# A change to a kernel

A Trainium2 kernel in raw Bass. Each change is traced through the code before it is run; then its result is given, and at the end why.

## The inputs

From the reference program:

~~~python
kernel_name = 'mk_flamingo_gated_d2_seqx_r2_8e8914'
~~~

The reference program's inputs, by name, type and shape:

~~~text
x: float32 [2, 2048, 512]
ctx_1024: float32 [2, 154, 512]
mask_Bx1xSxS2_ik1: int32 [2, 1, 2048, 154]
g_xattn: float32 [2]
g_ffn: float32 [2]
L0_xattn_wq: float32 [512, 512]
L0_xattn_wk: float32 [512, 512]
L0_xattn_wv: float32 [512, 512]
L0_xattn_wo: float32 [512, 512]
L0_xattn_bq: float32 [512]
L0_xattn_bk: float32 [512]
L0_xattn_bv: float32 [512]
L0_xattn_bo: float32 [512]
L0_ffn_gate_w: float32 [512, 64]
L0_ffn_shared_gate_w: float32 [512, 1]
L0_ffn_shared_gate_up_w: float32 [512, 2048]
L0_ffn_shared_down_w: float32 [1024, 512]
L0_ffn_expert_gate_up_w: float32 [64, 512, 512]
L0_ffn_expert_down_w: float32 [64, 256, 512]
L1_xattn_wq: float32 [512, 512]
L1_xattn_wk: float32 [512, 512]
L1_xattn_wv: float32 [512, 512]
L1_ffn_W_Q: float32 [512, 512]
L1_ffn_W_K: float32 [512, 512]
L1_ffn_W_O: float32 [512, 512]
L1_ffn_W_inv: float32 [512, 512]
L1_ffn_V_fwd: float32 [8, 512, 64]
L1_ffn_W_fwd: float32 [8, 512, 64]
L1_ffn_U_fwd: float32 [8, 512, 64]
L1_ffn_b_fwd: float32 [8, 512]
L1_ffn_V_inv: float32 [8, 512, 64]
L1_ffn_W_inv_exp: float32 [8, 512, 64]
L1_ffn_U_inv: float32 [8, 512, 64]
L1_ffn_b_inv: float32 [8, 512]
L1_ffn_router_w1: float32 [512, 512]
L1_ffn_router_b1: float32 [512]
L1_ffn_router_w2: float32 [8, 512]
L1_ffn_router_b2: float32 [8]
L1_ffn_alpha_bi: float32 []
L1_ffn_expert_bias: float32 [8]
~~~

## The kernel

This version passes the check below. Parts that the changes do not touch are left out, as marked.

~~~python
from contextlib import ExitStack
from itertools import count
import concourse.bass as bass
from concourse import mybir
F32, F16, BF16 = mybir.dt.float32, mybir.dt.float16, mybir.dt.bfloat16
U32, I32 = mybir.dt.uint32, mybir.dt.int32
ALU, ACT = mybir.AluOpType, mybir.ActivationFunctionType
AX = mybir.AxisListType
P = 128
D = 512
KT = D // P
BATCH, SEQ, CTX = 2, 2048, 154
T = BATCH * SEQ
BLK = 512
TPB = BLK // P
NBB = SEQ // BLK
NB = BATCH * NBB
HEADS, HD = 16, 32
HH = HEADS // 2
REM = CTX - P
HG = P // HD
E, TOPK, CAP = 64, 8, 256
SLOTS = E * CAP
EI = 256
IS = 1024
FB = IS // P
RH, KE, RR = 512, 8, 64
KR = KE * RR
WS = 256.0
# ... lines 30 to 32 left out
def semaphores(nc, ctx, tag, names):
    return {n: ctx.enter_context(nc.semaphore(f"{tag}_{n}")) for n in names.split()}
def sync_clear(nc, s):
    for sem in s.values():
# ... lines 37 to 44 left out
def sync_rows(nc, x, src, b, landed):
# ... lines 46 to 59 stand in the diff
        self.rstd = sb("rstd", [P, TPB], F32)
# ... lines 61 to 67 stand in the diff
        sync_rows(self.nc, self.block(b), src, b, self.s[f"x_in{b % self.nx}"])
    def vector_stats(self, b, half=None):
        v, s, x = self.nc.vector, self.s, self.block(b)
        if half != 1:
            v.wait_ge(*self.landed(b))
# ... lines 73 to 81 left out
    def scalar_deviation(self, b):
        a, s = self.nc.scalar, self.s
        a.wait_ge(s["mv"], b + 1)
        a.activation(self.sd[:, :], self.mv[:, :, 1], ACT.Sqrt, bias=self.K.eps[:, 0:1]).then_inc(s["sd"], 1)
    def vector_rstd(self, b):
        v, s = self.nc.vector, self.s
        v.wait_ge(s["sd"], b + 1)
        v.reciprocal(self.rstd[:, :], self.sd[:, :]).then_inc(s["rstd"], 1)
    def vector_z(self, n):
        v, s = self.nc.vector, self.s
        b, t = divmod(n, TPB)
        v.wait_ge(s["rstd"], b + 1)
        if n >= 2:
            v.wait_ge(s["lo"], n - 1)
        v.tensor_scalar(self.z[n % 2][:, :], self.block(b)[:, t, :], self.mv[:, t, 0:1], self.rstd[:, t:t + 1],
                        ALU.subtract, ALU.mult).then_inc(s["z"], 1)
    def scalar_high(self, n):
        a, s = self.nc.scalar, self.s
        a.wait_ge(s["z"], n + 1)
        if n >= self.nzs:
            a.wait_ge(s["turned"], n - self.nzs + 1)
        a.copy(self.zs[n % self.nzs][:, 0, :], self.z[n % 2][:, :]).then_inc(s["hi"], 1)
    def vector_low(self, n):
        v, s = self.nc.vector, self.s
        v.wait_ge(s["hi"], n + 1)
        zs = self.zs[n % self.nzs]
        v.tensor_tensor(zs[:, 1, :], self.z[n % 2][:, :], zs[:, 0, :], ALU.subtract).then_inc(s["lo"], 1)
    def halves_in(self, bank):
        return bank[:, :].bitcast(F16).rearrange("p (h k n) -> p h k n", h=2, k=KT)
    def tensor_turn(self, n, bank):
        t_, s = self.nc.tensor, self.s
        t_.wait_ge(s["lo"], n + 1)
        out = self.halves_in(bank)
        for h in range(2):
            for k in range(KT):
                mm = t_.transpose(out[:, h, k, :], self.zs[n % self.nzs][:, h, k * P:(k + 1) * P], self.K.id16[:, :])
        mm.then_inc(s["turned"], 1)
    def turn_out(self, n):
        return self.s["odd" if n % 2 else "even"], n // 2 + 1
    def tile_out(self, n):
        return self.turned(n // TPB)[:, :, :, (n % TPB) * P:(n % TPB + 1) * P]
    def scalar_turned(self, n, bank):
        a, s = self.nc.scalar, self.s
        a.wait_ge(s["turned"], n + 1)
        a.copy(self.tile_out(n), self.halves_in(bank)).then_inc(s["even"], 1)
    def vector_turned(self, n, bank):
        v, s = self.nc.vector, self.s
        v.wait_ge(s["turned"], n + 1)
        v.tensor_copy(self.tile_out(n), self.halves_in(bank)).then_inc(s["odd"], 1)
    def tensor_block(self, b):
        self.nc.tensor.wait_ge(self.s["even"], 2 * b + 2)
        self.nc.tensor.wait_ge(self.s["odd"], 2 * b + 2)
def place(h):
    return (h % HG) * (HH // HG) + h // HG
class Consts:
    def __init__(self, nc, ctx):
# ... lines 138 to 149 stand in the diff
                                    pattern=[[-1, P]], channel_multiplier=1).then_inc(s["eye"], 1)
# ... lines 151 to 155 left out
        def scalar():
            nc.scalar.wait_ge(s["gates_in0"], 16)
            nc.scalar.wait_ge(s["gates_in1"], 16)
            nc.scalar.activation(K.tg[:, :], K.gates[:, :], ACT.Tanh).then_inc(s["tanh"], 1)
# ... lines 160 to 171 left out
AT_SEMS = (Norm.SEMS + " w_in wk_in wv_in wo_in bias_in kbias_in mask_in kctx_in0 kctx_in1 rctx_in0 rctx_in1"
# ... lines 173 to 185 stand in the diff
            self.KTn = [sb(f"KT{g}", [P, KT, CTX]) for g in range(BATCH)]
            self.V, self.VR = [sb(f"V{g}", [P, D]) for g in range(BATCH)], [sb(f"VR{g}", [P, KT, P]) for g in range(BATCH)]
# ... lines 188 to 233 left out
        to = dict(wq=(self.wq32, "w_in"), wk=(self.wk, "wk_in"), wv=(self.wv, "wv_in"))
# ... lines 235 to 240 left out
    def sync_ahead(self, before):
# ... lines 242 to 252 left out
        e.wait_ge(*before.added)
        self.sync_first()
    def sync_first(self):
# ... lines 256 to 262 stand in the diff
    UPB = 2 * TPB
    UNITS = NB * UPB
# ... lines 265 to 267 left out
    NS = 3 if L0 else 2
    NP = 2 if L0 else 3
    behind = lag + (2 if L0 else 1)
    with ExitStack() as ctx:
        sb = lambda n, s_, d: ctx.enter_context(nc.sbuf_tensor(f"{tag}_{n}", s_, d))
        ps = lambda n, s_: ctx.enter_context(nc.psum_tensor(f"{tag}_{n}", s_, F32))
        gen = [ps(f"g{i}", [P, 512]) for i in range(4)]
        if L0:
# ... lines 276 to 288 stand in the diff
        mx, sm = ([sb(f"{n}{i}", [P, HH], F32) for i in range(3)] for n in ("mx", "sm"))
# ... lines 290 to 297 left out
            ctxb = (sb("ctx", [P, KT, CTX + P], F32), oT[:, :, :, :].bitcast(F32).rearrange("p h k n -> p (h k) n")
                    .rearrange("p (k a) n -> p k (a n)", a=2))
        else:
# ... lines 301 to 303 left out
            ctxb = A.ctxb
        kctx, rctx = [c[:, :, 0:CTX] for c in ctxb], [c[:, :, CTX:CTX + P] for c in ctxb]
# ... lines 306 to 312 stand in the diff
            if b == 0:
# ... lines 314 to 324 left out
                if L0:
                    at(-1, "biases", 0, 0)
                    at(-1, "split", 1, 0)
                    at(3, "keys", 1, 0)
                    for i, m in enumerate((0, 1, 4, 5)):
# ... lines 330 to 336 stand in the diff
            if b:
                for i in range(2 if L0 else 3):
                    at(max(n + turns[0] - early - (2 if L0 or b < 3 else 4) + i, 0), "stats", b, i)
            for t in range(TPB):
# ... lines 341 to 348 stand in the diff
                for gi in range(2):
                    at(n + VALS[2 * u + gi], "values", b, (u, gi))
            for t in range(TPB):
# ... lines 352 to 362 stand in the diff
            return s["p_vec"], (3 - by_scalar) * i + part - by_scalar + 1
# ... lines 364 to 373 left out
        def tensor():
# ... lines 375 to 377 left out
            def bank(key, freed):
                i = next(turns) % len(gen)
                if free[i]:
                    e.wait_ge(*free[i])
                bank_of[key], free[i] = gen[i], freed
                return gen[i]
# ... lines 384 to 389 left out
            def keys(g):
# ... lines 391 to 393 left out
                for m in range(KT):
                    out = bank(("k", g, m), (s["k_out"], KT * g + m + 1))
                    for i in range(KT):
                        mm = e.matmul(out[:, 0:CTX], wk[:, i, m * P:(m + 1) * P], kctx[g][:, i, :],
                                      start=(i == 0), stop=(i == KT - 1))
# ... lines 399 to 406 stand in the diff
                        if B == 0:
                            e.wait_ge(s["w_lo"], 1)
                    out = bank(("q", B, k), (s["q_out"], KT * B + k + 1))
                    split3(nc, out[:, :], lambda h, i: wq[:, h, i, k * P:(k + 1) * P],
                           lambda h, i: nrm.turned(B)[:, h, i, :], range(KT)).then_inc(s["q_mm"], 1)
# ... lines 412 to 455 left out
            for n in range(STEPS):
# ... lines 457 to 481 left out
                if 0 <= i < UNITS:
                    keys_turned(i, HH, 2)
# ... lines 484 to 508 stand in the diff
                        e.wait_ge(s["s_mm"], UPB * (B - 1))
                    src_ = bank_of["q", B, k]
# ... lines 511 to 517 left out
                elif what == "values":
# ... lines 519 to 525 left out
                    to = oT[:, 0, 2 * u + gi, :] if L0 else oF[:, 2 * u + gi, :]
# ... lines 527 to 532 stand in the diff
                e.wait_ge(s["neg"], 2 * i + part + 1)
# ... lines 534 to 539 left out
                for h in range(HG):
                    k = HG * part + h
                    to = sc[i % NS][:, k, :] if L0 else prob[i % NP][:, :].rearrange("p (n k) -> p k n", k=HH)[:, k, 0:CTX]
# ... lines 543 to 554 left out
            for n in range(STEPS):
# ... lines 556 to 562 left out
                for what in plan[n]:
                    piece(*what)
# ... lines 565 to 580 stand in the diff
                    e.scalar_tensor_tensor(to[:, 1, :, :], (A.x[3] if B else A.wq32)[:, :, :], WS, to[:, 0, :, :], ALU.mult,
                                           ALU.subtract).then_inc(s["w_lo"], 1)
                elif what == "biases":
                    e.wait_ge(s["bias_in"], 48)
# ... lines 585 to 597 stand in the diff
                        e.wait_ge(s["mask_in"], 16 * (B + 1))
# ... lines 599 to 601 left out
                    elif k == 1:
                        e.wait_ge(s["lim_got"], B + 1)
                        e.tensor_scalar(l[:, :, :], l[:, :, :], 1e30, -1e30, ALU.mult, ALU.add).then_inc(s["lim_wide"], 1)
# ... lines 605 to 623 left out
                elif what == "values" and L0:
# ... lines 625 to 629 left out
                    e.tensor_tensor(oT[:, 1, 2 * u + gi, :], bank_of["o", n][:, :], oT[:, 0, 2 * u + gi, :],
# ... lines 631 to 636 stand in the diff
                    e.wait_ge(s["x_bias"], n + 1)
                    e.scalar_tensor_tensor(x[:, k, :], bank_of["f", n][:, :], K.tgw[:, 0:1], x[:, k, :], ALU.mult, ALU.add
# ... lines 639 to 714 left out
# ... lines 715 to 720 stand in the diff
# ... lines 721 to 756 left out
        def sync():
            e = nc.sync
            def piece(what, B, k):
                if what == "load":
                    if B >= NX:
                        e.wait_ge(*A.stored(B - NX))
                    elif B == 1:
                        e.wait_ge(s["w_lo"], 1)
                    elif B == (4 if L0 else 2):
                        e.wait_ge(s["k_mm"], KT * BATCH)
                    elif B == 3 and L0:
# ... lines 768 to 773 stand in the diff
                        mask(B)
                elif what == "finish" and k == TPB - 1:
# ... lines 776 to 783 left out
            if L0:
# ... lines 785 to 794 left out
                e.dma_start(A.x[3][:, :, :], A.weights_of("wo")).then_inc(s["wo_in"], 16)
# ... lines 796 to 804 left out
# ... lines 805 to 830 stand in the diff
    def stored(self, b):
        return stored(self.s, len(self.x), b)
# ... lines 833 to 835 left out
def shared_and_route(nc, K, H, before, dst, zrows, ids, X):
    I, s, src, scat = H.I, H.s, H.src, H.scat
    NX = len(H.x)
    with ExitStack() as ctx:
        sb = lambda n, s_, d: ctx.enter_context(nc.sbuf_tensor(f"sh_{n}", s_, d))
        ps = lambda n, s_: ctx.enter_context(nc.psum_tensor(f"sh_{n}", s_, F32))
# ... lines 842 to 851 stand in the diff
        tri, ones = sb("tri", [P, P], BF16), sb("ones", [P, P], BF16)
# ... lines 853 to 865 left out
# ... lines 866 to 873 stand in the diff
        bank_of = {}
        def tensor():
# ... lines 876 to 878 left out
            def bank(key, freed):
                i = next(turns) % 3
                if free[i]:
                    e.wait_ge(*free[i])
                bank_of[key], free[i] = gen[i], freed
                return gen[i]
            def turn(n):
                nrm.tensor_turn(n, bank(("turn", n), nrm.turn_out(n)))
# ... lines 887 to 897 left out
            def positions(b):
# ... lines 899 to 903 left out
                for t in range(TPB):
                    e.matmul(pos[:, t, :], ones[:, :], tallyb[:, :], start=True, stop=False)
                    for t2 in range(t):
# ... lines 907 to 914 stand in the diff
# ... lines 915 to 918 left out
                    for j in range(2):
                        o = f % 4 * P
                        if b == 0 and f % 4 == 0:
                            e.wait_ge(s["w_lo"], 3 if f == 0 else 5)
# ... lines 923 to 927 left out
                    if b + 1 < NB and 0 <= f - look(b) - 2 < TPB:
                        turn((b + 1) * TPB + f - look(b) - 2)
# ... lines 930 to 936 stand in the diff
                    second = lambda ks, first, last: split3(
# ... lines 938 to 952 left out
# ... lines 953 to 960 stand in the diff
                if n % 2 == 0:
                    if b >= 2:
                        e.wait_ge(s["gu_mm"], FB * (b - 1))
                    nrm.scalar_turned(n, bank_of["turn", n])
            def choose(b):
                e.wait_ge(s["lg_sub"], b + 1)
                e.activation(ex[:, :, :], ex[:, :, :], ACT.Exp, scale=1.0 / WS).then_inc(s["ex_out"], 1)
                e.activation(sg[b % 2][:, :], LG[:, :, E], ACT.Exp, scale=-1.0 / WS).then_inc(s["sg_out"], 1)
            def split(n):
# ... lines 970 to 983 stand in the diff
                for f in range(FB):
# ... lines 985 to 990 left out
                    e.activation(silu[k % 2][:, :], gu[k % 2][:, 0, :], ACT.Silu, scale=1.0 / WS).then_inc(s["silu"], 1)
# ... lines 992 to 1005 left out
        def vector():
            e = nc.vector
            own = s["own"]
            def turned(n):
                b = n // TPB
                if n % 2:
                    if b >= 2:
                        e.wait_ge(s["gu_mm"], FB * (b - 1))
                    nrm.vector_turned(n, bank_of["turn", n])
# ... lines 1015 to 1059 left out
            def own_slots(b, part):
# ... lines 1061 to 1081 left out
                e.tensor_scalar(tokf[:, :], tokf[:, :], float(BLK), None, ALU.add).then_inc(own, 1)
                e.wait_ge(own, next(own_steps))
            def split(n):
# ... lines 1085 to 1101 stand in the diff
            e.memset(ones[:, :], 1.0)
# ... lines 1103 to 1107 left out
            e.wait_ge(own, next(own_steps))
            e.tensor_copy(empty.rearrange("p (n a) -> p n a", a=2)[:, :, 0], sloti[:, :]).then_inc(s["cleared"], 1)
# ... lines 1110 to 1155 left out
        def gpsimd():
# ... lines 1157 to 1165 left out
            for b in range(NB):
                e.wait_ge(s["route"], b + 1)
                first, last = {0: (7, FB), 1: (5, FB), NB - 1: (1, FB - 1)}.get(b, (1, FB))
# ... lines 1169 to 1174 left out
                for i, pace in enumerate(paces):
                    e.wait_ge(*pace)
                    for r in range(n * i // len(paces), n * (i + 1) // len(paces)):
                        t, j = divmod(r, TOPK)
                        e.indirect_dma_start(ids, bass.IndirectOffsetOnAxis(slotu[b % 2][:, t, j:j + 1], 0),
                                             pair[b % 2][:, t, j, :], None, bounds_check=SLOTS - 1, oob_is_err=False
# ... lines 1181 to 1195 stand in the diff
                keep_rows(t)
            e.wait_ge(s["cleared"], 1)
            e.dma_start(ids.rearrange("(p n) a -> p (n a)", p=P), empty).then_inc(s["ids_in"], 16)
            e.wait_ge(s["w_lo"], 1)
            H.sync_piece(4)
            e.wait_ge(s["w_lo"], 3)
# ... lines 1202 to 1210 left out
            for b in range(NB):
# ... lines 1212 to 1216 left out
                else:
                    X.sync_ahead(H, ids)
# ... lines 1219 to 1226 stand in the diff
        gpsimd()
# ... lines 1228 to 1231 left out
class Experts:
    NS = CAP // P
    NG = NS * 4
    def __init__(self, nc, ctx, K, I, ring, s, sems):
        sb = lambda n, s_, d: ctx.enter_context(nc.sbuf_tensor(f"ex_{n}", s_, d))
        self.nc, self.I, self.s, self.K = nc, I, s, K
        self.rows = sb("rows", [P, P, 2], F32)
        self.to, self.idxu, self.wt = (sb("to", [P, E * self.NS], U32), sb("idxu", [P, E * self.NS], U32),
                                       sb("wt", [P, E * self.NS], F32))
# ... lines 1241 to 1243 left out
        self.xgot = [sems.enter_context(nc.semaphore(f"ex_x{i}")) for i in range(self.NG)]
        self.st1 = [ring[i] for i in (4, 1, 3)]
        self.st2 = [ring[0][:, 0:2, :], ring[0][:, 2:4, :], ring[2][:, 0:2, :]]
# ... lines 1247 to 1253 left out
        self.nc.tensor.wait_ge(self.s["ids_in"], 16)
        for a, bank in enumerate(banks):
# ... lines 1256 to 1290 left out
    def sync_ahead(self, before, ids):
        for x in range(3):
            self.nc.sync.wait_ge(*before.stored(3 + x))
            self.sync_first(x)
        self.nc.sync.wait_ge(*before.stored(6))
        for x in range(2):
            self.sync_second(x)
        before.sync_scattered()
        self.nc.sync.dma_start(self.rows[:, :, :], ids.rearrange("(r n) a -> r n a", r=P)).then_inc(self.s["ids_in"], 16)
def experts(nc, K, X, before, zrows, dst, outer, A):
    I, s = X.I, X.s
    NS, NG = X.NS, X.NG
# ... lines 1303 to 1305 left out
        sb = lambda n, s_, d: ctx.enter_context(nc.sbuf_tensor(f"ex_{n}", s_, d))
# ... lines 1307 to 1313 left out
        to, wt, xg, xgot = X.to, X.wt, X.xg, X.xgot
# ... lines 1315 to 1380 left out
            def turned(x):
                e.wait_ge(s["x_mm"], NS * x + 1)
                if x >= 2:
                    e.wait_ge(s["up_mm"], x - 1)
                e.copy(xT[x % 2][:, :, :, 0:P], halves(tr[0])).then_inc(s["x_act"], 1)
# ... lines 1386 to 1419 left out
            def turned(x):
                e.wait_ge(s["x_mm"], NS * x + 2)
                if x >= 2:
                    e.wait_ge(s["up_mm"], x - 1)
                e.tensor_copy(xT[x % 2][:, :, :, P:2 * P], halves(tr[1])).then_inc(s["x_vec"], 1)
# ... lines 1425 to 1491 left out
FE_SEMS = (Norm.SEMS + " st0 st1 st2 w_in0 w_in1 w_in2 w_hi w_lo small_in c_mm c_hi c_lo sel iota"
           " own scan cz_hi cz_lo h_mm h_out r_mm r_out lg_mm lg lg_sub r_ex wr wt_mm wt_hi wt_lo p_mm c_out t"
# ... lines 1494 to 1503 stand in the diff
    def wide(self, n):
        return P if self.MAPS[n] == "bT" else D
# ... lines 1506 to 1508 left out
    def scalar_split(self, n, half, home):
        a, s, w, ks = self.nc.scalar, self.s, self.wide(n), slice(2 * half, 2 * half + 2)
        a.wait_ge(s[f"w_in{n % 3}"], 16 * (n // 3 + 1))
        a.activation(home[:, 0, ks, 0:w], self.stage[n % 3][:, ks, 0:w], ACT.Copy, scale=WS).then_inc(s["w_hi"], 1)
# ... lines 1513 to 1519 left out
    def vector_split(self, n, half, home):
        v, s, w, ks = self.nc.vector, self.s, self.wide(n), slice(2 * half, 2 * half + 2)
        v.wait_ge(s["w_hi"], 2 * n + half + 1)
        v.scalar_tensor_tensor(home[:, 1, ks, 0:w], self.stage[n % 3][:, ks, 0:w], WS, home[:, 0, ks, 0:w],
                               ALU.mult, ALU.subtract).then_inc(s["w_lo"], 1)
    def sync_ahead(self, before):
        for n in range(3):
            self.nc.sync.wait_ge(*before.stored(3 + n))
            self.sync_map(n)
        self.nc.sync.wait_ge(*before.stored(6))
        sync_rows(self.nc, self.x[0], self.src, 0, self.s["x_in0"])
def fused_experts(nc, K, F, before, dst):
    I, s, src = F.I, F.s, F.src
    PS = 1.0 / 64.0
    NX = 3
    NJ = 2 * KR // P
    QD = 32
    WR = 3 * QD
    with ExitStack() as ctx:
        sb = lambda n, s_, d: ctx.enter_context(nc.sbuf_tensor(f"fe_{n}", s_, d))
# ... lines 1540 to 1552 stand in the diff
        rT, fold = sb("rT", [P, BLK], F32), sb("fold", [P, 2 * KE], F32)
# ... lines 1554 to 1564 left out
        wq, wk, inv, inv_q, inv_k = *nrm.zT, czs[1], prodT[:, :, 0:KT, :], prodT[:, :, KT:NJ, :]
# ... lines 1566 to 1575 left out
        bank_of = {}
# ... lines 1577 to 1580 left out
            def bank(key, freed):
                i = next(turns) % 2
                if free[i]:
                    e.wait_ge(*free[i])
                bank_of[key], free[i] = gen[i], freed
                return gen[i]
            def turn(n):
                nrm.tensor_turn(n, bank(("turn", n), nrm.turn_out(n)))
# ... lines 1589 to 1705 left out
            def turned(n):
                b = n // TPB
                if n % 2 == 0:
                    if b >= 2:
                        e.wait_ge(s["p_mm"], NJ * (b - 1))
                    nrm.scalar_turned(n, bank_of["turn", n])
# ... lines 1712 to 1817 left out
            def turned(n):
                b = n // TPB
                if n % 2:
                    if b >= 2:
                        e.wait_ge(s["p_mm"], NJ * (b - 1))
                    nrm.vector_turned(n, bank_of["turn", n])
# ... lines 1824 to 2003 left out
def program(nc, I, out):
    scratch = lambda n, s, d: nc.dram_tensor(n, s, d, kind="Internal").ap()
    x1, x3, xp = scratch("x1", (T, D), F32), scratch("x3", (T, D), F32), scratch("xp", (T + SLOTS, D), F32)
    zrows, ids = scratch("zrows", (T, 2 * D), F16), scratch("ids", (SLOTS, 2), F32)
# ... lines 2008 to 2035 stand in the diff
# ... lines 2036 to 2066 left out
    I = {n: nc.dram_tensor(n, v.shape, mybir.dt.from_np(v.dtype), kind="ExternalInput").ap()
         for n, v in arrays.items()}
# ... lines 2069 to 2072 left out
~~~

## The check

Each version is built for the chip and then run in the instruction-level simulator with its race detector on. The run must end, and the outputs must be finite and agree with the reference within bounds. A version can fail by a data race, a semaphore race, a deadlock, NaN or inf, wrong values, a read of memory that it has not written, or a refusal by the build. The simulator fills memory that was never written with NaN and refuses most reads of bytes that still belong to an earlier tile.

## Change 1, to the kernel above

~~~diff
--- before.py
+++ after.py
@@ -46,14 +46,22 @@
     nc.sync.dma_start(x[:, :, :], src[b * BLK:(b + 1) * BLK, :].rearrange("(t p) d -> p t d", p=P)).then_inc(landed, 16)
 def stored(s, nx, b):
     return s[f"st{b % nx}"], 16 * (b // nx + 1)
+class Homes:
+    def __init__(self, nc, ctx):
+        sb = lambda n, shape, d: ctx.enter_context(nc.sbuf_tensor(f"hm_{n}", shape, d))
+        self.z = [sb(f"z{i}", [P, D], F32) for i in range(2)]
+        self.zs = [sb(f"zs{i}", [P, 2, D], F16) for i in range(4)]
+        self.zT = sb("zT", [P, 2, KT, BLK], F16)
+        self.w = sb("w", [P, 2, KT, D], F16)
+        self.q = sb("q", [P, KT, BLK], F32)
+        self.q16 = self.q[:, :, :].bitcast(F16).rearrange("p k (h n) -> p h k n", h=2)
+        self.gates32, self.gates = sb("wgt32", [P, KT, E + 1], F32), sb("wgt", [P, 2, KT, E + 1], F16)
 class Norm:
     SEMS = "x_in0 x_in1 x_in2 x_in3 x_in4 stat mv sd rstd z hi lo turned even odd"
-    def __init__(self, nc, ctx, tag, s, K, x, nturned=2, nzs=2, zT0=None):
+    def __init__(self, nc, ctx, tag, s, K, x, homes):
         sb = lambda n, shape, d: ctx.enter_context(nc.sbuf_tensor(f"{tag}_{n}", shape, d))
-        self.nc, self.s, self.K, self.x, self.nx, self.nturned, self.nzs = nc, s, K, x, len(x), nturned, nzs
-        self.z = [sb(f"z{i}", [P, D], F32) for i in range(2)]
-        self.zs = [sb(f"zs{i}", [P, 2, D], F16) for i in range(nzs)]
-        self.zT = [zT0 if zT0 and i == 0 else sb(f"zT{i}", [P, 2, KT, BLK], F16) for i in range(nturned)]
+        self.nc, self.s, self.K, self.x, self.nx, self.nzs = nc, s, K, x, len(x), len(homes.zs)
+        self.z, self.zs, self.zT = homes.z, homes.zs, [homes.zT]
         self.stats = sb("stats", [P, TPB, 6], F32)
         self.mv = sb("mv", [P, TPB, 2], F32)
         self.sd = sb("sd", [P, TPB], F32)
@@ -61,7 +69,7 @@
     def block(self, b):
         return self.x[b % self.nx]
     def turned(self, b):
-        return self.zT[b % self.nturned]
+        return self.zT[b % len(self.zT)]
     def landed(self, b):
         return self.s[f"x_in{b % self.nx}"], 16 * (b // self.nx + 1)
     def sync_load(self, b, src):
@@ -138,12 +146,10 @@
         sb = lambda n, s, d: ctx.enter_context(nc.sbuf_tensor(n, s, d))
         self.id32, self.id16, self.eps = sb("id32", [P, P], F32), sb("id16", [P, P], F16), sb("eps", [P, 1], F32)
         self.gates, self.tg, self.tgw = sb("gates", [P, 4], F32), sb("tg", [P, 4], F32), sb("tgw", [P, 4], F32)
-        self.idle = sb("idle", [P, 2], F32)
 def constants(nc, K, I, sync_ahead):
     with ExitStack() as own:
         s = semaphores(nc, own, "k", "zero eye gates_in0 gates_in1 tanh")
         def gpsimd():
-            nc.gpsimd.memset(K.idle[:, :], 0.0)
             nc.gpsimd.memset(K.id32[:, :], 0.0).then_inc(s["zero"], 1)
             nc.gpsimd.wait_ge(s["zero"], 1)
             nc.gpsimd.affine_select(out=K.id32[:, :], in_=K.id32[:, :], compare_op=ALU.not_equal, fill=1.0, base=0,
@@ -173,13 +179,13 @@
            " st0 st1 st2 st3 st4 w_hi w_lo bias blank own k_mm k_out v_mm v_out q_mm q_out s_mm clip neg expd rsum prob"
            " p_mm p_act p_vec o_mm o_hi o_lo f_mm f_out x_out x_bias lim_got lim_wide")
 class Attention:
-    def __init__(self, nc, ctx, I, layer, ring, s, src, wv=None, wq=None):
+    def __init__(self, nc, ctx, I, layer, ring, s, src, homes, wv=None):
         self.nc, self.I, self.layer, self.s, self.src = nc, I, layer, s, src
         sb = lambda n, s_: ctx.enter_context(nc.sbuf_tensor(f"at{layer}_{n}", s_, F32))
         self.x = [ring[i] for i in ((1, 0, 2, 3, 4) if layer == 0 else (0, 4, 1, 3, 2))]
         self.wq32 = self.x[1]
         self.wk = self.x[2 if layer else 4]
-        self.wv, self.wq = wv if layer else sb("wv", [P, KT, D]), wq
+        self.wv, self.wq, self.homes = wv if layer else sb("wv", [P, KT, D]), homes.w, homes
         if layer:
             self.ctxb = [self.x[g][:, :, 0:CTX + P] for g in (3, 4)]
             self.mine = sb("mine", [P, HG])
@@ -256,7 +262,7 @@
         sync_rows(self.nc, self.x[0], self.src, 0, self.s["x_in0"])
     def stored(self, b):
         return stored(self.s, len(self.x), b)
-def attention(nc, K, A, dst, sync_ahead, maps_ahead=None):
+def attention(nc, K, A, dst, sync_ahead, rows_ahead=None, maps_ahead=None):
     I, layer, src, s = A.I, A.layer, A.src, A.s
     L0 = layer == 0
     tag = f"at{layer}"
@@ -276,13 +282,12 @@
             S = ps("S", [P, HH, 256])
         Sh = ([S[:, HG * i:HG * i + HG, :] for i in range(2)] if L0 else
               [maps_ahead.gen[:, :, :].rearrange("p b (k n) -> p (b k) n", n=256), ps("S", [P, HG, 256])[:, :, :]])
-        nrm = Norm(nc, ctx, tag, s, K, A.x, nturned=1, nzs=4)
-        wq = sb("wq", [P, 2, KT, D], F16) if L0 else A.wq
-        wk, wv = A.wk, A.wv
+        nrm = Norm(nc, ctx, tag, s, K, A.x, A.homes)
+        wq, wk, wv = A.wq, A.wk, A.wv
         KTn = [sb(f"KT{g}", [P, KT, CTX], F32) for g in range(BATCH)] if L0 else A.KTn
         V = [sb(f"V{g}", [P, D], F32) for g in range(BATCH)] if L0 else A.V
         VR = [sb(f"VR{g}", [P, KT, P], F32) for g in range(BATCH)] if L0 else A.VR
-        qT = [sb(f"qT{i}", [P, KT, BLK], F32) for i in range(2)]
+        qT = [A.homes.q, sb("qT1", [P, KT, BLK], F32)]
         sc = [sb(f"s{i}", [P, HH if L0 else HG, CTX], F32) for i in range(NS)]
         prob = [sb(f"p{i}", [P, HH * (P + HD)], F32) for i in range(NP)]
         pT = [sb(f"pT{i}", [P, HH + 2, BLK], F32) for i in range(2)]
@@ -306,7 +311,7 @@
         TURNS = ((-10, -10, -9, -9), (-7, -6, -5, -4) if L0 else (-8, -7, -4, -3))
         VALS, FIN = ((7, 8, 11, 12), (13, 13, 14, 14)) if L0 else ((6, 7, 10, 11), (12, 12, 13, 13))
         plan = {n: [] for n in range(-1, STEPS)}
-        for b in range(NB):
+        for b in range(NB + 1 if rows_ahead else NB):
             n = b * UPB
             at = lambda m, *what: plan[max(m, -1)].append(what)
             turns, proj = TURNS if b != 1 else ((-6, -6, -5, -5), (-4, -3, -2, -2))
@@ -330,7 +335,7 @@
                         at(m, "value_rows", i // 2, i % 2)
             if b:
                 at(n + (-10 if b == 1 else turns[0]) - 12, "load", b, 0)
-            if L0:
+            if L0 and b < NB:
                 for i, m in enumerate((8, 7, 7)):
                     at(n - m, "limits", b, i)
             early = 2 if b == 1 else 3 if L0 or b == 2 else 4
@@ -341,8 +346,10 @@
                 for lead, what in ((-early, "prepare"), (1 - early, "low"), (0, "turn")):
                     if b:
                         at(n + turns[t] + lead, what, b, t)
-                if L0:
+                if L0 and b < NB:
                     at(n + t, "bias", b, t)
+            if b == NB:
+                break
             for m in range(KT):
                 at(n + proj[m], "project", b, m)
             for u in range(2):
@@ -352,11 +359,15 @@
                 at(n + FIN[t], "finish", b, t)
         for i, m in enumerate((1, 1, 2, 3) if maps_ahead else ()):
             at(UNITS + m, "maps", i // 2, i % 2)
-        rank = dict(low=0, turn=2, prepare=3)
+        for i, m in enumerate((4, 5, 5) if rows_ahead else ()):
+            plan[UNITS + m].append(("split_ahead", 0, i))
+        rank = dict(split_ahead=0, low=0, turn=2, prepare=3)
         for n in range(STEPS):
             plan[n].sort(key=lambda what: rank.get(what[0], 1))
         bank_of = {}
         by_scalar = 2 if L0 else 1
+        def whose(b, t=0):
+            return (rows_ahead.nrm, 0, t) if b == NB else (nrm, b, b * TPB + t)
         def left(i, part):
             if part < by_scalar:
                 return s["p_act"], by_scalar * i + part + 1
@@ -399,8 +410,8 @@
                     mm.then_inc(s["k_mm"], 1)
             def piece(what, B, k):
                 if what == "turn":
-                    n = B * TPB + k
-                    nrm.tensor_turn(n, bank(("turn", n), nrm.turn_out(n)))
+                    nm, _, n = whose(B, k)
+                    nm.tensor_turn(n, bank(("turn", B, k), nm.turn_out(n)))
                 elif what == "project":
                     if k == 0:
                         nrm.tensor_block(B)
@@ -484,25 +495,27 @@
             if maps_ahead:
                 e.wait_ge(s["expd"], 2 * UNITS - 1)
                 maps_ahead.tensor_first()
+            if rows_ahead:
+                e.wait_ge(rows_ahead.s["turned"], TPB)
             e.wait_ge(s["f_mm"], TPB * NB)
         def scalar():
             e = nc.scalar
             scale = HD ** -0.5 / WS
             def piece(what, B, k):
-                n = B * TPB + k if what in ("prepare", "turn") else 0
+                nm, b, n = whose(B, 0 if what == "values" else k)
                 if what == "stats":
                     if k == 1:
-                        nrm.scalar_deviation(B)
+                        nm.scalar_deviation(b)
                 elif what == "split":
                     e.wait_ge(s["wo_in" if B else "w_in"], 16)
                     e.activation((wo if B else wq)[:, 0, :, :], (A.x[3] if B else A.wq32)[:, :, :], ACT.Copy, scale=WS
                                  ).then_inc(s["w_hi"], 1)
                 elif what == "prepare":
-                    nrm.scalar_high(n)
+                    nm.scalar_high(n)
                 elif what == "turn" and n % 2 == 0:
                     if B:
                         e.wait_ge(s["q_mm"], KT * B)
-                    nrm.scalar_turned(n, bank_of["turn", n])
+                    nm.scalar_turned(n, bank_of["turn", B, k])
                 elif what == "project":
                     e.wait_ge(s["q_mm"], KT * B + k + 1)
                     if k == 0 and B >= 2:
@@ -527,6 +540,8 @@
                     e.copy(to, bank_of["o", n][:, :]).then_inc(s["o_hi"], 1)
                 elif what == "maps":
                     maps_ahead.scalar_split(B, k, maps_ahead.early[B])
+                elif what == "split_ahead":
+                    rows_ahead.scalar_split(k)
             def exps(i, part):
                 if not 0 <= i < UNITS:
                     return
@@ -565,16 +580,19 @@
             e.wait_ge(s["o_hi"], 4 * NB)
             if maps_ahead:
                 e.wait_ge(maps_ahead.s["w_hi"], 4)
+            if rows_ahead:
+                e.wait_ge(rows_ahead.s["w_hi"], 3)
+                e.wait_ge(rows_ahead.s["even"], 2)
         def vector():
             e = nc.vector
             own, step = s["own"], own_steps
             def piece(what, B, k):
-                n = B * TPB + k if what in ("prepare", "low", "turn", "finish") else 0
+                nm, b, n = whose(B, 0 if what == "values" else k)
                 if what == "stats":
                     if k < 2:
-                        nrm.vector_stats(B, k)
+                        nm.vector_stats(b, k)
                     if k == (1 if L0 else 2):
-                        nrm.vector_rstd(B)
+                        nm.vector_rstd(b)
                 elif what == "split":
                     e.wait_ge(s["w_hi"], B + 1)
                     to = wo if B else wq
@@ -585,13 +603,13 @@
                     e.tensor_scalar(bqs[:, :], bq[:, :], HD ** -0.5, None, ALU.mult)
                     e.tensor_scalar(tbo[:, :], bo[:, :], K.tg[:, 0:1], None, ALU.mult).then_inc(s["bias"], 1)
                 elif what == "prepare":
-                    nrm.vector_z(n)
+                    nm.vector_z(n)
                 elif what == "low":
-                    nrm.vector_low(n)
+                    nm.vector_low(n)
                 elif what == "turn" and n % 2:
                     if B:
                         e.wait_ge(s["q_mm"], KT * B)
-                    nrm.vector_turned(n, bank_of["turn", n])
+                    nm.vector_turned(n, bank_of["turn", B, k])
                 elif what == "limits":
                     l = lim[B % 2]
                     if k == 0:
@@ -631,6 +649,8 @@
                                     ALU.subtract).then_inc(s["o_lo"], 1)
                 elif what == "maps":
                     maps_ahead.vector_split(B, k, maps_ahead.early[B])
+                elif what == "split_ahead":
+                    rows_ahead.vector_split(k)
                 elif what == "finish" and L0:
                     x = nrm.block(B)
                     e.wait_ge(s["f_mm"], n + 1)
@@ -715,6 +735,9 @@
             e.wait_ge(s["x_out" if L0 else "f_out"], TPB * NB)
             if maps_ahead:
                 e.wait_ge(maps_ahead.s["w_lo"], 4)
+            if rows_ahead:
+                e.wait_ge(rows_ahead.s["w_lo"], 3)
+                e.wait_ge(rows_ahead.s["odd"], 2)
         def gpsimd():
             e = nc.gpsimd
             def piece(what, B, k):
@@ -768,6 +791,9 @@
                         e.wait_ge(s["w_lo"], 2)
                     if B in (3, 4) and not L0:
                         e.wait_ge(s["v_mm"], 2 * BATCH)
+                    if B == NB:
+                        rows_ahead.nrm.sync_load(0, dst)
+                        return
                     nrm.sync_load(B, src)
                     if L0:
                         e.wait_ge(s["lim_got"], B)
@@ -805,26 +831,41 @@
         gpsimd()
         sync()
         nc.all_engine_barrier(sem_only=True)
-SH_SEMS = (Norm.SEMS + " st0 st1 st2 st3 st4 zst0 zst1 cleared ids_in wg_in w_in0 w_in1 w_in2 w_in3 w_hi w_lo tri iota own"
+SH_SEMS = (Norm.SEMS + " st0 st1 st2 st3 st4 zst0 zst1 zst2 zst3 cleared ids_in wg_in w_in0 w_in1 w_in2 w_in3 w_hi w_lo tri iota own"
            " lg_mm lg_sub ex_out sg_out chosen pos_mm pos_far pos_set eq route gu_mm silu a ahi alo f_mm x_out")
 class Shared:
     ORDER = (0, 2, 1, 3, 4, 5)
-    def __init__(self, nc, ctx, I, ring, s, src):
-        self.nc, self.I, self.s, self.src = nc, I, s, src
+    def __init__(self, nc, ctx, K, I, ring, s, src, homes):
+        self.nc, self.I, self.s, self.src, self.homes = nc, I, s, src, homes
         self.x = [ring[i] for i in (3, 0, 2, 4, 1)]
+        self.nrm = Norm(nc, ctx, "sh", s, K, self.x, homes)
         self.slots = [ring[i] for i in (4, 1, 0, 2)]
         self.scat = [ctx.enter_context(nc.semaphore(f"sh_scat{i}")) for i in range(2)]
         up = I["L0_ffn_shared_gate_up_w"].rearrange("(k p) n -> p k n", p=P)
         down = I["L0_ffn_shared_down_w"].rearrange("(k p) n -> p k n", p=P)
         self.pieces = [up[:, :, n * 512:(n + 1) * 512] for n in range(4)] + [down[:, 4 * n:4 * n + 4, :] for n in range(2)]
+    def first(self, n):
+        h = self.homes
+        if n == 1:
+            return h.gates32[:, :, :], (self.s["wg_in"], 16), h.gates[:, :, :, :]
+        return self.staged(n // 2)[0][:, :, :], self.staged(n // 2)[1], h.w[:, :, :, :] if n == 0 else h.q16
+    def scalar_split(self, n):
+        a, (staged, landed, to) = self.nc.scalar, self.first(n)
+        a.wait_ge(*landed)
+        a.activation(to[:, 0, :, :], staged, ACT.Copy, scale=WS).then_inc(self.s["w_hi"], 1)
+    def vector_split(self, n):
+        v, (staged, _, to) = self.nc.vector, self.first(n)
+        v.wait_ge(self.s["w_hi"], n + 1)
+        v.scalar_tensor_tensor(to[:, 1, :, :], staged, WS, to[:, 0, :, :], ALU.mult, ALU.subtract
+                               ).then_inc(self.s["w_lo"], 1)
     def staged(self, i):
         return self.slots[i % 4], (self.s[f"w_in{i % 4}"], 16 * (i // 4 + 1))
     def sync_piece(self, i):
         slot, (landed, _) = self.staged(i)
         self.nc.sync.dma_start(slot[:, :, :], self.pieces[self.ORDER[i]]).then_inc(landed, 16)
     def sync_ahead(self, before):
-        self.nc.sync.wait_ge(*before.stored(3))
-        sync_rows(self.nc, self.x[0], self.src, 0, self.s["x_in0"])
+        self.nc.sync.dma_start(self.homes.gates32[:, :, :], self.I["gates65"].rearrange("(k p) n -> p k n", p=P)
+                               ).then_inc(self.s["wg_in"], 16)
         for i in range(3):
             self.nc.sync.wait_ge(*before.stored(4 + i))
             self.sync_piece(i)
@@ -842,10 +883,11 @@
         gen = [ps(f"g{i}", [P, 512]) for i in range(3)]
         gu = [ps(f"gu{i}", [P, 2, 512]) for i in range(2)]
         LG = ps("LG", [P, TPB, E + 1])
-        nrm = Norm(nc, ctx, "sh", s, K, H.x)
-        wgu = [sb(f"wgu{n}", [P, 2, KT, 512], F16) for n in range(4)]
+        nrm, homes = H.nrm, H.homes
+        nrm.zT.append(sb("zT1", [P, 2, KT, BLK], F16))
+        wgu = [homes.w, sb("wgu1", [P, 2, KT, 512], F16), homes.q16, sb("wgu3", [P, 2, KT, 512], F16)]
         wdn = sb("wdn", [P, 2, FB, D], F16)
-        wgt32, wgt = sb("wgt32", [P, KT, E + 1], F32), sb("wgt", [P, 2, KT, E + 1], F16)
+        wgt = homes.gates
         actT = sb("actT", [P, 2, FB, BLK], F16)
         act32 = [sb(f"a{i}", [P, BLK], F32) for i in range(2)]
         silu = [sb(f"si{i}", [P, BLK], F32) for i in range(2)]
@@ -866,8 +908,7 @@
         sg = [sb(f"sg{i}", [P, TPB], F32) for i in range(2)]
         home = [lambda h, n=n: wgu[n][:, h, :, :] for n in range(4)]
         home += [lambda h, n=n: wdn[:, h, 4 * n:4 * n + 4, :] for n in range(2)]
-        pieces = [(H.staged(i)[0][:, :, :], H.staged(i)[1], home[H.ORDER[i]]) for i in range(len(H.ORDER))]
-        pieces.insert(1, (wgt32[:, :, :], (s["wg_in"], 16), lambda h: wgt[:, h, :, :]))
+        pieces = {i + 1: (H.staged(i)[0][:, :, :], H.staged(i)[1], home[H.ORDER[i]]) for i in range(2, len(H.ORDER))}
         empty = eq[:, 0, 0:2 * P // E, :].rearrange("p a b -> p (a b)")
         own_steps = count(1)
         look = lambda b: 2 if b == 0 else 1
@@ -907,8 +948,6 @@
                         e.matmul(pos[:, t, :], ones[:, :], M[:, t2, :], start=False, stop=False)
                     mm = e.matmul(pos[:, t, :], tri[:, :], M[:, t, :], start=False, stop=True)
                 mm.then_inc(s["pos_mm"], 1)
-            for t in range(TPB):
-                turn(t)
             logits(0)
             for b in range(NB):
                 for f in range(FB):
@@ -930,7 +969,7 @@
                 if b + 1 < NB:
                     logits(b + 1)
                 if b == 0:
-                    e.wait_ge(s["w_lo"], len(pieces))
+                    e.wait_ge(s["w_lo"], len(H.ORDER) + 1)
                 for t in range(TPB):
                     n = TPB * b + t
                     out = bank(("f", n), (s["x_out"], n + 1))
@@ -953,8 +992,8 @@
         def scalar():
             e = nc.scalar
             def high(n):
-                if n >= 2:
-                    e.wait_ge(s[f"zst{n % 2}"], 16 * (n // 2))
+                if n >= 4:
+                    e.wait_ge(s[f"zst{n % 4}"], 16 * (n // 4))
                 nrm.scalar_high(n)
             def turned(n):
                 b = n // TPB
@@ -970,14 +1009,6 @@
                 staged, landed, half = pieces[n]
                 e.wait_ge(*landed)
                 e.activation(half(0), staged, ACT.Copy, scale=WS).then_inc(s["w_hi"], 1)
-            split(0)
-            nrm.scalar_deviation(0)
-            for t in range(0, TPB, 2):
-                high(t)
-                high(t + 1)
-                turned(t)
-            split(1)
-            split(2)
             choose(0)
             for b in range(NB):
                 nxt = b + 1 < NB
@@ -1085,17 +1116,6 @@
                 staged, _, half = pieces[n]
                 e.wait_ge(s["w_hi"], n + 1)
                 e.scalar_tensor_tensor(half(1), staged, WS, half(0), ALU.mult, ALU.subtract).then_inc(s["w_lo"], 1)
-            nrm.vector_stats(0)
-            split(0)
-            nrm.vector_rstd(0)
-            for t in range(0, TPB, 2):
-                nrm.vector_z(t)
-                nrm.vector_z(t + 1)
-                nrm.vector_low(t)
-                nrm.vector_low(t + 1)
-                turned(t + 1)
-            split(1)
-            split(2)
             e.wait_ge(s["tri"], 2)
             e.wait_ge(s["iota"], 3)
             e.tensor_copy(tri[:, :], one32[:, :])
@@ -1181,15 +1201,15 @@
                                              ).then_inc(scat[b % 2], 16)
             for i in range(2):
                 e.wait_ge(scat[i], 16 * TPB * TOPK * (NB // 2))
-                e.wait_ge(s[f"zst{i}"], 16 * (NB * TPB // 2))
+            for i in range(4):
+                e.wait_ge(s[f"zst{i}"], 16 * (NB * TPB // 4))
             X.gpsimd_first(zrows)
         def sync():
             e = nc.sync
             def keep_rows(n):
                 e.wait_ge(s["lo"], n + 1)
-                e.dma_start(zrows[n * P:(n + 1) * P, :], nrm.zs[n % 2][:, :, :].rearrange("p h d -> p (h d)")
-                            ).then_inc(s[f"zst{n % 2}"], 16)
-            e.dma_start(wgt32[:, :, :], I["gates65"].rearrange("(k p) n -> p k n", p=P)).then_inc(s["wg_in"], 16)
+                e.dma_start(zrows[n * P:(n + 1) * P, :], nrm.zs[n % 4][:, :, :].rearrange("p h d -> p (h d)")
+                            ).then_inc(s[f"zst{n % 4}"], 16)
             e.wait_ge(*before.stored(NB - 1))
             H.sync_piece(3)
             for t in range(TPB):
@@ -1219,8 +1239,8 @@
                 e.wait_ge(s["x_out"], TPB * b + TPB)
                 e.dma_start(dst[b * BLK:(b + 1) * BLK, :].rearrange("(t p) d -> p t d", p=P),
                             nrm.block(b)[:, :, :]).then_inc(s[f"st{b % NX}"], 16)
-            for i in range(2):
-                e.wait_ge(s[f"zst{i}"], 16 * (NB * TPB // 2))
+            for i in range(4):
+                e.wait_ge(s[f"zst{i}"], 16 * (NB * TPB // 4))
         tensor()
         scalar()
         vector()
@@ -1494,10 +1514,10 @@
            " w_mm pp p_hi p_lo f_mm x_out ready blank")
 class Fused:
     MAPS = ("W_Q", "router_w1T", "W_invT", "W_K", "V_fwd", "W_OT", "W_fwd", "W_inv_exp", "V_inv", "U_fwd", "U_inv", "bT")
-    def __init__(self, nc, ctx, I, ring, s, src, zT0, h0):
-        self.nc, self.I, self.s, self.src, self.zT0, self.h0 = nc, I, s, src, zT0, h0
+    def __init__(self, nc, ctx, I, ring, s, src, homes, h0):
+        self.nc, self.I, self.s, self.src, self.homes, self.h0 = nc, I, s, src, homes, h0
         self.gen = ctx.enter_context(nc.psum_tensor("fe_g", [P, 2, 512], F32))
-        self.early = zT0, h0[:, :, :].bitcast(F16).rearrange("p k (h n) -> p h k n", h=2)
+        self.early = homes.zT, h0[:, :, :].bitcast(F16).rearrange("p k (h n) -> p h k n", h=2)
         self.x = [ring[i] for i in (4, 3, 2)]
         self.cz = [ring[i] for i in (1, 0)]
         self.stage = (self.x[1], self.x[2], self.cz[1])
@@ -1540,13 +1560,14 @@
         ps = lambda n, s_: ctx.enter_context(nc.psum_tensor(f"fe_{n}", s_, F32))
         gen = [F.gen[:, i, :] for i in range(2)]
         trio = [ps(f"p{i}", [P, 3, 512]) for i in range(2)]
-        nrm = Norm(nc, ctx, "fe", s, K, F.x, zT0=F.zT0)
+        nrm = Norm(nc, ctx, "fe", s, K, F.x, F.homes)
+        nrm.zT.append(sb("zT1", [P, 2, KT, BLK], F16))
         left, right = ([sb(f"{n}{i}", [P, 2, KT, KR], F16) for i in range(2)] for n in ("lf", "rt"))
         router = [sb(f"ro{i}", [P, 2, KT, RH], F16) for i in range(2)]
         up = sb("up", [P, 2, NJ, D], F16)
         cz = F.cz
-        czs = [sb(f"czs{i}", [P, 2, KT, BLK], F16) for i in range(2)]
-        h32 = [F.h0, sb("h1", [P, KT, BLK], F32)]
+        czs = [F.homes.w, sb("czs1", [P, 2, KT, BLK], F16)]
+        h32 = [F.h0, F.homes.q]
         prodT = sb("prodT", [P, 2, NJ, BLK], F16)
         t32, p32, c32 = ([sb(f"{n}{i}", [P, BLK], F32) for i in range(2)] for n in ("t", "pp", "c"))
         r2, r2w = sb("r2", [P, KT, KE], F32), sb("r2w", [P, 2, KT, QD], F32)
@@ -2008,28 +2029,28 @@
     with ExitStack() as ctx, ExitStack() as sh_sems:
         ring = [ctx.enter_context(nc.sbuf_tensor(f"ring{i}", [P, TPB, D], F32)) for i in range(5)]
         K = Consts(nc, ctx)
+        homes = Homes(nc, ctx)
         at_s = semaphores(nc, ctx, "at", AT_SEMS)
         sh_s = semaphores(nc, sh_sems, "sh", SH_SEMS)
         ex_s = semaphores(nc, ctx, "ex", EX_SEMS)
-        H = Shared(nc, ctx, I, ring, sh_s, x1)
+        H = Shared(nc, ctx, K, I, ring, sh_s, x1, homes)
         with ExitStack() as own:
-            A = Attention(nc, own, I, 0, ring, at_s, I["x"])
+            A = Attention(nc, own, I, 0, ring, at_s, I["x"], homes)
             def sync_first():
                 A.sync_first()
                 A.sync_weights("wq", "wk")
             constants(nc, K, I, sync_first)
-            attention(nc, K, A, x1, lambda: H.sync_ahead(A))
-        fe_zT0 = ctx.enter_context(nc.sbuf_tensor("fe_zT0", [P, 2, KT, BLK], F16))
+            attention(nc, K, A, x1, lambda: H.sync_ahead(A), rows_ahead=H)
         fe_h0 = ctx.enter_context(nc.sbuf_tensor("fe_h0", [P, KT, BLK], F32))
         with ExitStack() as own1:
-            A1 = Attention(nc, own1, I, 1, ring, at_s, xp, fe_h0, fe_zT0)
+            A1 = Attention(nc, own1, I, 1, ring, at_s, xp, homes, fe_h0)
             with ExitStack() as own:
                 X = Experts(nc, own, K, I, ring, ex_s, ctx)
                 shared_and_route(nc, K, H, A, xp, zrows, ids, X)
                 experts(nc, K, X, H, zrows, xp, ctx, A1)
             sh_sems.close()
-            F = Fused(nc, ctx, I, ring, semaphores(nc, ctx, "fe", FE_SEMS), x3, fe_zT0, fe_h0)
-            attention(nc, K, A1, x3, lambda: F.sync_ahead(A1), F)
+            F = Fused(nc, ctx, I, ring, semaphores(nc, ctx, "fe", FE_SEMS), x3, homes, fe_h0)
+            attention(nc, K, A1, x3, lambda: F.sync_ahead(A1), maps_ahead=F)
         fused_experts(nc, K, F, A1, out)
 def layout(inputs):
     import numpy as np
~~~

### Trace

1. Hunks in order.
- `Homes`: allocates z (2), zs (4), zT, w, q with its F16 view q16, gates32 and gates. `Norm` borrows z, zs and `[homes.zT]`.
- `turned` uses `len(self.zT)`. `K.idle` and its memset go.
- `Attention`: wq becomes homes.w and qT[0] becomes homes.q.
- The plan gains a trip b = NB and `split_ahead`. `whose` picks the norm, and turn banks are keyed (B, k). End waits are added on tensor, scalar and vector.
- Sync loads x1 block 0 when B == NB.
- `Shared`: owns its norm, `first` and two split methods, and loads gates65 in `sync_ahead`. zst goes from 2 to 4 semaphores and the prologue goes.
- `Fused`: early[0] is homes.zT, czs[0] is homes.w, h32[1] is homes.q.

2. Plan for b = 8 in layer 0. NB = 8 and UPB = 8, so n = 64, with turns (-10,-10,-9,-9) and early 3. Load falls at 42, stats at 49 and 50, prepare at 51,51,52,52, low at 52,52,53,53, turn at 54,54,55,55. The `break` stops project, values and finish; limits and bias are guarded. Block 7 projects at 49 to 52. Its finish is at 69 and 70, so plan keys 68 and 69 exist for `split_ahead`.

3. Load: is the target free and the source written? `A.stored(3)` gives st3 >= 16. Shared x[0] is ring[3], which is also A.x[3], the buffer of block 3. The source is x1 block 0; the same queue waited `stored(0)` before loading block 5. Both DMAs have therefore landed, and the load raises x_in0 of the shared set, which `landed(0)` expects.

4. z and zs: could new tile 0 overwrite z[0] while old tile 30 is still being read? `vector_z(0)` has no lo wait below n = 2. Vector earlier ran `vector_turned(31)`, which waits turned >= 32; that follows the tensor wait lo >= 32. Low 30 and 31, and the scalar highs before them, are complete. For zs, scalar at step 49 waited q_mm >= 29; project of block 7 follows `tensor_block(7)`, which needs odd >= 16 and hence turned >= 32. zs[0..3] are free at step 51. At step 52 the rank puts low before prepare, so `vector_z(2)` finds lo >= 1 reachable.

5. zT has only one copy in attention. For B = 8 both evacuations wait `s["q_mm"]` >= 4*8 = 32, all projections, and project 7 ends at step 52. The wait comes after its producer, so there is neither an overwrite nor a cycle. The tensor bank uses `nm.turn_out(n)`, shared even or odd 1 and 2, which the evacuations raise.

6. homes.w under `split_ahead` 0 at step 68: scalar already waited q_mm 32 in project 7, and vector waits w_hi raised after that, so all reads of wq are done. homes.q under split 2 at 69: qT[0] last holds block 6, units 48 to 55. Scalar's exps on those units wait `neg`, which follows the score matmuls, and they precede 69. That order closes the overwrite.

7. Does the split deadlock? Scalar at 68 needs w_in0, issued by `H.sync_ahead` after stored(4), and stored(6) is needed for the third piece. Vector's finish of block 7 stands behind the split, so the sync call must precede block 7's store. The call line is left out. The layer 1 maps at UNITS+1 to UNITS+3 already need their sync_ahead loads before finish 7 at UNITS+4 and +5, and its call waits stored(6), so the shared call site lies between the two finishes. In layer 0 finish 6 is at 62, before 68. No cycle on the printed lines.

8. Split numbering: first(0) is staged(0), to w; first(1) is the gates; first(2) is staged(1), and ORDER[1] = 2, to wgu[2] = q16. The dict keys are 3 to 6, seven splits in all, equal to `len(H.ORDER) + 1`. Sync's w_lo 1 frees ring[4] for piece 4, and w_lo 3 frees ring[1] for piece 5. q16 is [P, 2, KT, 512] over 8192 bytes; each half is [P, 4, 512], as the staged slot is. Any left-out use of `pieces` as a list is not visible.

9. Removed prologue in shared: its waits were on stats, turns and splits 0 to 2. Attention now ends with turned >= 4, w_hi >= 3, w_lo >= 3, even >= 2, odd >= 2, then the all-engine barrier. Tile 0's bytes survive into logits in homes.zT, and zT1 is appended before block 1 is turned.

10. zst: 32 tiles over four counters give 8 stores each, 128, matching 16*(NB*TPB//4). high(4) waits zst0 >= 16, and keep_rows(0) reads zs[0] before that. Each store of a slot is waited before the next write of that slot, so counts cannot mix.

11. Layer 1: early[0] moves from the old wq buffer to homes.zT. It is written at UNITS+1, after scalar's q_mm 32, and vector follows w_hi. In fused, `*nrm.zT` has two entries because the append comes first, so wq names homes.zT, as the early split left it. homes.w and homes.q have no reader left after attention's barrier.

12. Space. Homes is 4096+8192+8192+8192+8192+1040+1040 = 38944 bytes. Layer 0 gains about 2 KiB and shared loses about 4 KiB. Fused goes from 49152 to 55328 for the affected names. Its printed or inferable buffers sum near 202000 of the about 208 KiB usable that the Trainium skill gives. Left-out allocations decide the rest, and experts carries about 30 KiB more with unseen sizes, so neither total can be formed. `K.idle` has no reader in the printed lines.

13. Forecast: every traced overwrite is closed by a wait. The riskiest new access is the early evacuation into the single homes.zT, closed by q_mm >= 32. The remaining doubt is space in experts and fused, and left-out users of removed names. A pass is expected.

Verdict before the run: it passes the check (chance of passing: 79 in 100).

### Result

The version passed the check.

## Why change 1 passed

A near version failed with a semaphore race:

~~~text
SemaphoreRace: Activation (I-9735) waits for semaphore $180 sh_zst0 >= 48, which can be met by SP (I-12266) (incremented it to 48) and also by SP (I-12270) (incremented it to 64): on hardware the wait may pass after either.
~~~

From that version to this one (the hunks that bear on the fault; 13 others are left out):

~~~diff
--- before.py
+++ after.py
@@ -849,5 +832,5 @@
         sync()
         nc.all_engine_barrier(sem_only=True)
-SH_SEMS = (Norm.SEMS + " st0 st1 st2 st3 st4 zst0 zst1 cleared ids_in wg_in w_in0 w_in1 w_in2 w_in3 w_hi w_lo tri iota own"
+SH_SEMS = (Norm.SEMS + " st0 st1 st2 st3 st4 zst0 zst1 zst2 zst3 cleared ids_in wg_in w_in0 w_in1 w_in2 w_in3 w_hi w_lo tri iota own"
            " lg_mm lg_sub ex_out sg_out chosen pos_mm pos_far pos_set eq route gu_mm silu a ahi alo f_mm x_out")
 class Shared:
@@ -1013,5 +994,5 @@
             def high(n):
                 if n >= 4:
-                    e.wait_ge(s[f"zst{n % 2}"], 16 * (n // 2 - 1))
+                    e.wait_ge(s[f"zst{n % 4}"], 16 * (n // 4))
                 nrm.scalar_high(n)
             def turned(n):
@@ -1221,5 +1202,6 @@
             for i in range(2):
                 e.wait_ge(scat[i], 16 * TPB * TOPK * (NB // 2))
-                e.wait_ge(s[f"zst{i}"], 16 * (NB * TPB // 2))
+            for i in range(4):
+                e.wait_ge(s[f"zst{i}"], 16 * (NB * TPB // 4))
             X.gpsimd_first(zrows)
         def sync():
@@ -1228,5 +1210,5 @@
                 e.wait_ge(s["lo"], n + 1)
                 e.dma_start(zrows[n * P:(n + 1) * P, :], nrm.zs[n % 4][:, :, :].rearrange("p h d -> p (h d)")
-                            ).then_inc(s[f"zst{n % 2}"], 16)
+                            ).then_inc(s[f"zst{n % 4}"], 16)
             e.wait_ge(*before.stored(NB - 1))
             H.sync_piece(3)
@@ -1258,6 +1240,6 @@
                 e.dma_start(dst[b * BLK:(b + 1) * BLK, :].rearrange("(t p) d -> p t d", p=P),
                             nrm.block(b)[:, :, :]).then_inc(s[f"st{b % NX}"], 16)
-            for i in range(2):
-                e.wait_ge(s[f"zst{i}"], 16 * (NB * TPB // 2))
+            for i in range(4):
+                e.wait_ge(s[f"zst{i}"], 16 * (NB * TPB // 4))
         tensor()
         scalar()
~~~

The easiest place to break is the recycling of the four `zs` tiles while `keep_rows` still copies them to DRAM. In the passing version `high(n)` waits `s[f"zst{n % 4}"], 16 * (n // 4)`, and `keep_rows` increments the same `zst{n % 4}`. The store of tile n+4 needs `lo`, hence the high part of tile n+4, which waited for store n. So each semaphore has at most one store in flight.

The near version kept four slots but two semaphores, waiting `16 * (n // 2 - 1)`. For n = 8 that is `zst0` >= 48, meant for the store of tile 4. The store of tile 6 needs only `zst0` >= 32 at its own `high`, so it can be in flight as well. The message names increments to 48 and 64; by the counts these are likely tiles 4 and 6.

The message reports that the wait can be met by either of two increments, and that on hardware it may pass after either. The Trainium skill's DMA page gives the mechanism: engines finish independently, and a later DMA's partial counts can fill an earlier one's. Tile 8 could then overwrite `zs[0]` while it is still being read.

Before the change, two slots, two semaphores and `16 * (n // 2)` also left one store in flight per semaphore.

The trace in hindsight. The forecast was right. Step 10 decided the semaphore risk: 32 tiles over four counters give 8 stores, 128 counts each, and high(4) waits `zst0` >= 16.

Steps 6, 7, 8 and 12 rested partly on left-out lines: the use of `qT`, the `sync_ahead` call site, uses of `pieces`, and the full allocations. The pass settles for the build and simulator that space suffices, that no removed name is missed, and that the splits do not deadlock. Step 13 named the `homes.zT` evacuation as riskiest; its wait holds too, though the near version's run tested the `zst` recycling instead.

To carry over. When a change deepens a ring of tiles drained by DMA, check that each store that a wait on a completion semaphore does not count is ordered after the wait or after the stores that it counts. Here a semaphore per slot, waited before that slot is rewritten, gives that order, and the older count on a shared semaphore did not.
